# A change to a kernel

A Trainium2 kernel in raw Bass. Each change is traced through the code before it is run; then its result is given, and at the end why.

## The inputs

The reference program's inputs, by name, type and shape:

~~~text
L0_attn_inp: float32 [1, 1024, 256]
L0_attn_rms_w: float32 [256]
L0_attn_w_qkv: float32 [256, 6144]
L0_attn_k_pos: float32 [32, 64, 64]
L0_attn_v_pos: float32 [32, 64, 64]
L0_attn_kc_w: float32 [32, 64, 64, 64]
L0_attn_kc_b: float32 [32, 64]
L0_attn_vc_w: float32 [32, 64, 64, 64]
L0_attn_vc_b: float32 [32, 64]
L0_attn_mem_kv: float32 [2, 32, 4, 64]
L0_attn_w_comb: float32 [256, 96]
L0_attn_b_comb: float32 [96]
L0_attn_w_out: float32 [2048, 256]
L0_ffn_w1: float32 [1024, 256]
L0_ffn_b1: float32 [1024]
L0_ffn_w2: float32 [256, 1024]
L0_ffn_b2: float32 [256]
~~~

## The kernel

This version passes the check below. Parts that the changes do not touch are left out, as marked.

~~~python
from contextlib import ExitStack
import concourse.bass as bass
from concourse import mybir
F32 = mybir.dt.float32
F32R = mybir.dt.float32r
ALU = mybir.AluOpType
ACT = mybir.ActivationFunctionType
AX = mybir.AxisListType
P = 128
S, DIM, H, DH = 1024, 256, 32, 64
W = 128
CBS = 64
NB = S // CBS
T = S // P
KT = DIM // P
NP = H // 2
DFF = 1024
FT = DFF // P
SCALE = DH ** -0.5
NEG = -1e30
LN_EPS, RMS_EPS, Q_EPS = 1e-5, 1.1920929e-07, 1e-8
WARM = 18
ROUND = 1.5 * 2 ** 23
PRO_ITEMS = ([f"{n}{j}" for n in ("xr", "pos") for j in range(4)] + ["k0", "k1", "v0", "v1"]
             + [f"xn{j}" for j in range(4)] + ["t0", "t1", "g0", "g1"]
             + [f"{n}{j}" for n in ("w1", "w2") for j in range(4)])
FFN_ITEMS = [f"h{g}_{f}" for g in range(2) for f in range(FT)]
FFN_OUT = [f"f{g}_{j}" for g in range(2) for j in range(2)]
ORDER = PRO_ITEMS + [x for g in range(2) for x in FFN_ITEMS[g * FT:(g + 1) * FT] + FFN_OUT[g * 2:g * 2 + 2]] + ["q0", "q1"]
RING0 = len(ORDER)
PAIR_ITEMS = ["k0", "k1", "v0", "v1", "q0", "q1", "c0", "c1", "t0", "t1"]
RING_PER_PAIR = len(PAIR_ITEMS)
assert RING0 % 2 == 0 and all(int(x[-1]) % 2 == n % 2 for n, x in enumerate(ORDER))
def layer(nc, inp, rms_w, w_qkv, k_pos, v_pos, kc_w, kc_b, vc_w, vc_b, w_comb, b_comb, w_out,
          w1, b1, w2, b2, out):
    with ExitStack() as ctx:
        def sb(name, shape, dtype=F32, at=ctx):
            return at.enter_context(nc.sbuf_tensor(name, shape, dtype))
        def sem(name):
            return ctx.enter_context(nc.semaphore(name))
# ... lines 41 to 49 left out
            g_h = sb("g_h", [P, FT, 512], F32R, at=early)
            g_l = sb("g_l", [P, FT, 512], F32R, at=early)
        conv_w = [sb(f"conv_w{s}", [P, 2, DH, CBS]) for s in (1, 0)][::-1]
        proj_w = [sb(f"proj_w{s}", [P, KT, 3, P]) for s in range(2)]
        out_w = [sb(f"out_w{s}", [P, DIM]) for s in range(2)]
        conv_b = [sb(f"conv_b{s}", [P, P]) for s in range(2)]
        with ExitStack() as early:
            xn_h = sb("xn_h", [P, KT, S], F32R, at=early)
            xn_l = sb("xn_l", [P, KT, S], F32R, at=early)
        kqv1 = sb("kqv1", [P, 4, S])
        kz = [[sb(f"kz{s}{h}", [P, S]) for h in range(2)] for s in range(1)]
        kz.append([kqv1[:, 0], kqv1[:, 1]])
        q_T = [sb("q_T0", [P, S]), kqv1[:, 2]]
        v_T = sb("v_T", [P, S])
        v_tok = [sb("v_tok0", [P, T, P]), kqv1[:, 3].rearrange("p (t n) -> p t n", t=T)]
        kvb = sb("kvb", [P, CBS, 64])
        s_neg = sb("s_neg", [P, 2, 2, 2 * W])
        with ExitStack() as early:
            xr_xn = sb("xr_xn", [P, T, DIM], at=early)
            xr_T = sb("xr_T", [P, KT, S], at=early)
        with ExitStack() as early:
            w1_T = sb("w1_T", [P, KT, DFF], F32R, at=early)
            w2_T = sb("w2_T", [P, FT, DIM], F32R, at=early)
        prob = sb("prob", [P, 4, 2, 2 * W])
        turned_o = sb("turned_o", [P, 2, 2, 4 * P])
        prob_T = turned_o[:, 0].rearrange("p a (c n) -> p a c n", c=4)
        o_T = turned_o[:, 1]
        ncol = sb("ncol", [P, T, 2])
        lsum = sb("lsum", [P, T, 2])
        rinv = sb("rinv", [P, T, 2])
        rloc = sb("rloc", [P, T, 2])
        gate_p = sb("gate_p", [P, 2, T, 2])
        gate = sb("gate", [P, NP, 2, T, 2])
# ... lines 83 to 120 left out
        bank = [ctx.enter_context(nc.psum_tensor(f"bank{n}", [P, 512], F32)) for n in range(8)]
        ring, p_conv, p_sim, p_pt, p_o, p_y = bank[0:2], bank[2], bank[3:5], bank[5], bank[6], bank[7]
# ... lines 123 to 131 left out
        consts = sem("consts")
# ... lines 133 to 139 left out
        filled = [sem(f"ring_filled{n}") for n in range(2)]
# ... lines 141 to 145 left out
        w_split = sem("w_split")
        xr_T_ready, x_split = sem("xr_T_ready"), [sem(f"x_split{n}") for n in range(2)]
        xn_h_ready, gh_ready, g_split = sem("xn_h_ready"), sem("gh_ready"), sem("g_split")
        cchain, lchain = sem("cchain"), sem("lchain")
        sim_done, sim_read, exp_done = sem("sim_done"), sem("sim_read"), sem("exp_done")
        r_ready, p_ready, pt_done, pt_evac = sem("r_ready"), sem("p_ready"), sem("pt_done"), sem("pt_evac")
        pv_done, o_evac, y_done, y_added = sem("pv_done"), sem("o_evac"), sem("y_done"), sem("y_added")
        step_begun, split_begun = sem("step_begun"), sem("split_begun")
        stored = sem("stored")
        FREE_SIM, FREE_EXP, FREE_PT, FREE_PV, FREE_Y, FREE_BANK = 2, 4, 4, 2, 3, 1
        def wait_filled(eng, k):
            eng.wait_ge(filled[k % 2], k // 2 + 1)
        def pro(name):
            return ORDER.index(name)
        class Pair:
            def __init__(self, i, s):
                self.i, self.s, self.p = i, s, i * 2 + s
                self.nxt = None if s == -1 else (1 - s)
                self.nxt_use = i + s
            def ordinal_last(self, name):
                return self.p * (RING_PER_PAIR // 2) + (RING0 // 2 + 1)
            def ordinal(self, name):
                return self.p * (RING_PER_PAIR // 2) + (RING0 // 2 + PAIR_ITEMS.index(name) // 2 + 1)
        def ring_wait_free(pe, b, ordinal):
            pe.wait_ge(emptied[b], ordinal - 1)
        block = ctx.enter_context(nc.Block())
        @block.sync
        def _(sp):
            def load_proj(q, s):
                for kt in range(KT):
                    sp.dma_start(proj_w[s][:, kt], w_qkv[kt * P:(kt + 1) * P].rearrange("c (j n) -> c j n", j=3)[:, :, bass.ds(q * P, P)]).then_inc(proj_in[s], 16)
            def load_conv(q, s):
                for kv, src in enumerate((kc_w, vc_w)):
                    for h in range(2):
                        sp.dma_start(conv_w[s][64 * h:64 * h + 64, kv],
                                     src[bass.ds(q * 2 + h, 1)].rearrange("a o i t -> (a i) o t")).then_inc(conv_in[s], 16)
            def load_bias(q, s):
                for kv, src in enumerate((kc_b, vc_b)):
                    for h in range(2):
                        r = 32 * kv + 16 * h
                        sp.dma_start(conv_b[s][r:r + 16, 64 * kv:64 * kv + 64],
                                     src[bass.ds(q * 2 + h, 1)].broadcast_to([16, DH])).then_inc(bias_in[s], 16)
            def load_outw(q, s):
                sp.dma_start(out_w[s][:], w_out[bass.ds(q * P, P)]).then_inc(outw_in[s], 16)
            for g in range(4):
                sp.dma_start(acc[:, 2 * g:2 * g + 2], inp[0, 256 * g:256 * g + 256].rearrange("(b p) c -> p b c", p=P)).then_inc(x_in[g], 16)
            sp.dma_start(rms_c[:], rms_w.rearrange("(k p) -> p k", p=P), allow_slow_non_contiguous=True).then_inc(rms_in, 16)
            load_proj(0, 0)
            for n, src in enumerate((k_pos, v_pos)):
                sp.dma_start(pos_raw[64 * n:64 * n + 64], src.rearrange("h t d -> t h d")).then_inc(pos_in, 16)
            sp.dma_start(w1_s, w1.rearrange("(j p) c -> p j c", p=P)).then_inc(w12_in, 16)
            sp.dma_start(w2_s, w2.rearrange("(j p) f -> p j f", p=P)).then_inc(w12_in, 16)
# ... lines 198 to 210 left out
            def pair(i, s):
                p = i * 2 + s
                sp.wait_ge(filled[1], p * (RING_PER_PAIR // 2) + (RING0 // 2 - 2))
                load_proj(p + 2, s)
                sp.wait_ge(conv_evac, p + 1)
                load_conv(p + 2, s)
                load_bias(p + 2, s)
                sp.wait_ge(y_done, p * 4 + (FREE_Y + 4))
                load_outw(p + 2, s)
# ... lines 220 to 222 left out
            for m in range(4):
                sp.wait_ge(y_added, 4 * (NP - 1) + m + 1 + FREE_BANK)
                sp.dma_start(out[0, 256 * m:256 * m + 256].rearrange("(b p) c -> p b c", p=P),
                             acc[:, 2 * m:2 * m + 2]).then_inc(stored, 16)
            sp.wait_ge(stored, 64)
        @block.gpsimd
        def _(pool):
            n = [0]
            def link(ins):
                n[0] += 1
                ins.then_inc(pch, 1)
                pool.wait_ge(pch, n[0])
# ... lines 235 to 242 left out
            link(pool.memset(ones[:], 1.0))
            def split_weights(slot, use, q):
                split_high(slot, use, 0)
                split_high(slot, use, 1)
                split_low(slot, q, 0)
                split_low(slot, q, 1)
            def split_high(slot, use, kt):
                if kt == 0:
                    pool.wait_ge(proj_in[slot], (use + 1) * 32)
                    pool.sem_inc(split_begun, 1)
                pool.tensor_copy(out=pw_h[:, kt], in_=proj_w[slot][:, kt]).then_inc(w_split, 1)
            def split_low(slot, q, kt):
                pool.wait_ge(w_split, q * 4 + (kt + 2))
                pool.tensor_tensor(out=pw_l[:, kt], in0=proj_w[slot][:, kt], in1=pw_h[:, kt], op=ALU.subtract).then_inc(w_split, 1)
                if kt == KT - 1:
                    pool.wait_ge(w_split, q * 4 + 4)
            link(pool.memset(kvb[:], 0.0))
            link(pool.memset(kz[0][0][64:128], 0.0))
            link(pool.memset(kz[0][1][0:64], 0.0))
            pool.sem_inc(consts, 1)
            split_weights(0, 0, 0)
            pool.wait_ge(xr_T_ready, 4)
            for b in range(2):
                pool.wait_ge(emptied[b], pro(f"xr{2 + b}") // 2 + 1)
            for kt in range(KT):
                pool.tensor_tensor(out=xr_l[:, kt, 512:1024], in0=xr_T[:, kt, 512:1024], in1=xr_h[:, kt, 512:1024],
                                   op=ALU.subtract).then_inc(x_split[1], 1)
            link(pool.memset(mask_l[:], 0.0))
# ... lines 271 to 287 left out
            link(pool.tensor_copy(out=cv_bd[:], in_=cv_f[:]))
            pool.tensor_copy(out=pc_T[:].rearrange("p (b n) -> p b n", b=T), in_=cv_f[:].unsqueeze(1).broadcast_to([P, T, P])).then_inc(consts, 1)
            pool.sem_inc(sim_read, FREE_SIM)
            pool.sem_inc(exp_done, FREE_EXP)
            pool.sem_inc(pt_done, FREE_PT)
            pool.sem_inc(pv_done, FREE_PV)
            pool.sem_inc(y_done, FREE_Y)
            for bank_free in (pt_evac, o_evac, y_added):
                pool.sem_inc(bank_free, FREE_BANK)
            def build(q, slot, kv):
                for h in range(2):
                    r = slice(64 * h, 64 * h + 64)
                    src = (kz[slot][h] if kv == 0 else v_T)[r, 0:512].rearrange("p (n t) -> p t n", t=CBS)
                    pos = pos_T[r, bass.ds(q, 1), kv].rearrange("p a t -> p (a t)").unsqueeze(2).broadcast_to([64, CBS, NB // 2])
                    c = 32 * kv + 16 * h
                    pool.tensor_tensor(out=kvb[r, :, c:c + NB // 2], in0=src, in1=pos, op=ALU.add).then_inc(bd_ready, 1)
                    pool.wait_ge(bd_ready, q * 4 + (2 * kv + h + 1))
            pool.wait_ge(emptied[0], pro("v0") // 2 + 1)
            pool.wait_ge(emptied[1], pro("pos3") // 2 + 1)
            build(0, 0, 0)
            build(0, 0, 1)
            pool.wait_ge(small_in, 64)
            pool.wait_ge(xn_ready, T)
            b2b = b2_r[:].unsqueeze(1).broadcast_to([P, 2, DIM])
            for m in range(4):
                pool.tensor_tensor(out=acc[:, 2 * m:2 * m + 2], in0=acc[:, 2 * m:2 * m + 2], in1=b2b, op=ALU.add).then_inc(b2_added, 1)
            pool.wait_ge(b2_added, 4)
            pool.wait_ge(filled[1], pro("q1") // 2 + 1)
            split_weights(1, 0, 1)
            for b in range(2):
                pool.wait_ge(filled[b], pro(f"h1_{FT - 2 + b}") // 2 + 1)
            link(pool.memset(kz[1][0][64:128], 0.0))
            link(pool.memset(kz[1][1][0:64], 0.0))
            pool.sem_inc(consts, 1)
            def pair(i, s, prep, split):
                pr = Pair(i, s)
                def scale(b):
                    lo = 0 if b else W
                    pool.wait_ge(r_ready, pr.p * T + (b + 1))
                    pool.tensor_tensor(out=prob[:, b % 4, :, lo:], in0=prob[:, b % 4, :, lo:],
                                       in1=rloc[:, b].unsqueeze(2).broadcast_to([P, 2, 2 * W - lo]), op=ALU.mult).then_inc(p_ready, 1)
                scale(0)
                if prep:
                    pool.wait_ge(conv_done, pr.p + 1)
                    pool.wait_ge(emptied[0], pr.ordinal("k0"))
                    build(pr.p + 1, pr.nxt, 0)
                    pool.wait_ge(emptied[0], pr.ordinal("v0"))
                    build(pr.p + 1, pr.nxt, 1)
                for b in range(1, T):
                    scale(b)
                    if split and b == 2:
                        pool.wait_ge(filled[1], pr.ordinal("q1"))
                    if split and b in (2, 3):
                        split_high(s, i + 1, b - 2)
                    if split and b in (4, 5):
                        split_low(s, pr.p + 2, b - 4)
# ... lines 344 to 349 left out
        def _(pe):
            def item_pro(name, fn):
                k = pro(name)
                if k >= 2:
                    pe.wait_ge(emptied[k % 2], k // 2)
                fn(ring[k % 2]).then_inc(filled[k % 2], 1)
            def tr4(blocks):
                def f(ps):
                    for j, a in enumerate(blocks):
                        w = a.shape[0]
                        last = pe.transpose(ps[:, j * w:(j + 1) * w], a, ident[0:w, 0:w])
                    return last
                return f
            def project(j, half):
                def f(ps):
                    parts = [(w, x, kt) for kt in range(KT) for w, x in ((pw_h, xr_h), (pw_l, xr_h), (pw_h, xr_l))]
                    for n, (w, x, kt) in enumerate(parts):
                        last = pe.matmul(ps[:], w[:, kt, j, :], x[:, kt, half * 512:half * 512 + 512],
                                         start=(n == 0), stop=(n == len(parts) - 1))
                    return last
                return f
            def v_back(half):
                return tr4([v_T[:, (4 * half + j) * P:(4 * half + j + 1) * P] for j in range(4)])
            def conv(slot, t0, t1):
                for t in range(t0, t1):
                    g = 64 * (t % 2)
                    last = pe.matmul(p_conv[g:g + 64, 0:128], kvb[:, t, :],
                                     conv_w[slot][:, :, :, t].rearrange("p a o -> p (a o)"),
                                     start=(t < 2), stop=(t >= CBS - 2), skip_group_check=True)
                return last
# ... lines 380 to 406 left out
                def f(ps, g=g):
                    for j in range(4):
                        for kt in range(KT):
                            last = pe.matmul(ps[:, j * 96:(j + 1) * 96], xr_T[:, kt, (4 * g + j) * P:(4 * g + j + 1) * P],
                                             wcomb[:, kt], start=(kt == 0), stop=(kt == KT - 1))
                    return last
# ... lines 413 to 420 left out
            for g in range(2):
                for b in range(2):
                    pe.wait_ge(emptied[b], pro(f"w2{2 + b}") // 2 + 1)
                for ft in range(FT):
                    def f(ps, g=g, ft=ft):
                        for kt in range(KT):
                            for x in (xn_h, xn_l):
                                last = pe.matmul(ps[:], w1_T[:, kt, ft * P:(ft + 1) * P], x[:, kt, g * 512:g * 512 + 512],
                                                 start=(kt == 0 and x is xn_h), stop=(kt == KT - 1 and x is xn_l))
                        return last
                    item_pro(f"h{g}_{ft}", f)
                for j in range(2):
                    def f(ps, g=g, j=j):
                        for m in range(2):
                            for ft in range(FT):
                                if j == m == 0:
                                    pe.wait_ge(g_split, FT * g + ft + 1)
                                for x in (g_h, g_l):
                                    last = pe.matmul(ps[:, m * DIM:(m + 1) * DIM], x[:, ft, (2 * j + m) * P:(2 * j + m + 1) * P],
                                                     w2_T[:, ft], start=(ft == 0 and x is g_h), stop=(ft == FT - 1 and x is g_l))
                        return last
                    item_pro(f"f{g}_{j}", f)
            for half in range(2):
                item_pro(f"q{half}", project(0, half))
            pe.wait_ge(bd_ready, 4)
            pe.wait_ge(bd2_ready, 4)
            pe.wait_ge(conv_in[0], 64)
            conv(0, 0, CBS).then_inc(conv_done, 1)
            def sim(p, s, b):
                if b == 1:
                    pe.wait_ge(y_added, p * 4 + FREE_BANK)
                pe.wait_ge(sim_read, p * T + (b + 1))
                lo = (b - 1) * W if b else 0
                for h in range(2):
                    last = pe.matmul(p_sim[b % 2][:, h * 256 + (0 if b else W):(h + 1) * 256], q_T[s][:, b * P:(b + 1) * P],
                                     kz[s][h][:, lo:(b + 1) * W], start=True, stop=True)
                last.then_inc(sim_done, 1)
            def pair(i, s, prep):
                pr = Pair(i, s)
                p, nx = pr.p, pr.nxt
                def item(name, fn):
                    b = int(name[1])
                    ring_wait_free(pe, b, pr.ordinal(name) if prep else pr.ordinal_last(name))
                    fn(ring[b]).then_inc(filled[b], 1)
                def turn_probs(b):
                    pe.wait_ge(p_ready, p * T + (b + 1))
                    pe.wait_ge(pt_evac, p * T + (b + FREE_BANK))
                    for h in range(2):
                        for c in range(0 if b else 1, 2):
                            last = pe.transpose(p_pt[:, (2 * h + c) * P:(2 * h + c + 1) * P],
                                                prob[:, b % 4, h, c * W:(c + 1) * W], ident[:])
                    last.then_inc(pt_done, 1)
                def pv(b):
                    pe.wait_ge(pt_evac, p * T + (b + 1 + FREE_BANK))
                    for c in range(0 if b else 1, 2):
                        for h in range(2):
                            last = pe.matmul(p_o[64 * h:64 * h + 64, (b % 4) * P:(b % 4 + 1) * P],
                                             v_tok[s][:, b - 1 + c, 64 * h:64 * h + 64], prob_T[:, b % 2, 2 * h + c, :],
                                             start=False, stop=True, skip_group_check=True)
                    last.then_inc(pv_done, 1)
                def comp_out(half):
                    pe.wait_ge(emptied[half], pr.ordinal(f"c{half}") if prep else pr.ordinal_last(f"c{half}"))
                    pe.wait_ge(o_evac, p * 2 + (half + FREE_BANK))
                    pe.matmul(p_o[:], cv_bd[:], pc_T[:, half * 512:half * 512 + 512], start=True, stop=False,
                              skip_group_check=True)
                def y(j):
                    half = j // 2
                    if j % 2 == 0:
                        pe.wait_ge(o_evac, p * 2 + (half + 1 + FREE_BANK))
                        pe.wait_ge(outw_in[s], (i + 1) * 16)
                    bank_y = p_y
                    if j < 3:
                        pe.wait_ge(y_added, p * 4 + (j + FREE_BANK))
                    else:
                        pe.wait_ge(sim_read, p * T + (T + FREE_SIM))
                        bank_y = p_sim[1]
                    for m in range(2):
                        c = (2 * (j % 2) + m) * P
                        last = pe.matmul(bank_y[:, m * DIM:(m + 1) * DIM], o_T[:, half, c:c + P], out_w[s][:], start=True, stop=True)
                    last.then_inc(y_done, 1)
                pe.wait_ge(conv_evac, p + 1)
                for h in range(2):
                    pe.matmul(ck_ps[64 * h:64 * h + 64, 16 * h:16 * h + 16], conv_s[:, 0:64], sel[:, 16 * h:16 * h + 16],
                              start=True, stop=True, skip_group_check=True)
                pe.matmul(cv_ps, sel_v[:].rearrange("p a b -> p (a b)"), conv_s[:, 64:128], start=True, stop=True,
                          skip_group_check=True).then_inc(sel_done, 1)
                if prep:
                    pe.wait_ge(w_split, p * 4 + 8)
                    item("k0", project(1, 0))
                    item("k1", project(1, 1))
                pe.wait_ge(ckcv, p + 1)
                pe.wait_ge(pt_evac, p * T + FREE_BANK)
                for g in range(4):
                    last = pe.matmul(p_pt[32 * g:32 * g + 32, 0:256], ck_bd[:], q_T[s][:, g * 256:(g + 1) * 256],
                                     start=True, stop=True, skip_group_check=True)
                last.then_inc(csT_done, 1)
                sim(p, s, 1)
                pe.wait_ge(csT_evac, p + 1)
                for j in range(2):
                    last = pe.transpose(p_conv[:, 256 + j * P:256 + (j + 1) * P], cs_T[:, j * P:(j + 1) * P], ident[:])
                last.then_inc(csim_done, 1)
                if prep:
# ... lines 523 to 530 left out
                    def f(ps, half=half):
                        for j in range(4):
                            last = pe.transpose(ps[0:96, j * P:(j + 1) * P],
                                                c_p[:, 4 * half + j].rearrange("p a n -> p (a n)").bitcast(F32), ident[:])
                        return last
# ... lines 536 to 538 left out
                for b in range(T):
# ... lines 540 to 543 left out
                    if prep:
                        if b == 0:
                            for half in range(2):
                                pe.wait_ge(emptied[half], pr.ordinal(f"v{half}"))
                                item(f"t{half}", v_back(half))
                        else:
                            if b == 1:
                                pe.wait_ge(bd_ready, p * 4 + 8)
                                pe.wait_ge(bd2_ready, p * 4 + 8)
                                pe.wait_ge(conv_in[nx], (pr.nxt_use + 1) * 64)
                                pe.wait_ge(csim_read, p + 1)
                            conv(nx, 8 * (b - 1), 8 * b)
                    if b == 4:
                        comp_out(1)
                    pv(b)
                    if b in (5, 6):
                        y(b - 5)
                if prep:
                    conv(nx, 56, CBS).then_inc(conv_done, 1)
                    sim(p + 1, nx, 0)
                y(2)
                y(3)
            pe.wait_ge(consts, 5)
            for b in range(2):
                pe.wait_ge(emptied[b], pro(f"q{b}") // 2 + 1)
            sim(0, 0, 0)
            with pe.Fori(0, NP // 2 - 1) as i:
                pair(i, 0, True)
                pair(i, 1, True)
            pair(NP // 2 - 1, 0, True)
            pair(NP // 2 - 1, 1, False)
        @block.scalar
        def _(act):
            def item_pro(name):
                k = pro(name)
                assert k % 2 == 0
                act.wait_ge(filled[0], k // 2 + 1)
                return ring[0]
            def take(name, slot, ps):
                if name == "k0":
                    act.copy(kz[slot][0][0:64, 0:512], ps[0:64, :])
                    return act.copy(kz[slot][1][64:128, 0:512], ps[64:128, :])
                if name == "v0":
                    return act.copy(v_T[:, 0:512], ps[:])
                if name == "q0":
                    return act.mul(q_T[slot][:, 0:512], ps[:], SCALE)
                if name == "t0":
                    return act.copy(v_tok[slot][:, 0:4].rearrange("p b n -> p (b n)"), ps[:])
                return act.copy(pc_T[0:96, 0:512], ps[0:96, :])
            def load_table(func):
                act.activation(unused[:, 0:1], unused[:, 1:2], func)
            act.wait_ge(consts, 1)
            load_table(ACT.Sqrt)
            for r in range(2):
# ... lines 598 to 604 left out
            for m in range(4):
                wait_filled(act, pro(f"pos{m}"))
                act.copy(pos_T[:, 4 * m:4 * m + 4].rearrange("p a b c -> p (a b c)"), ring[m % 2][:]).then_inc(emptied[m % 2], 1)
            def abs_sums(n, w_s):
                act.wait_ge(w12_in, 32)
                for half in range(2):
                    part = w_s[:, 4 * half:4 * half + 4] if n == 0 else w_s[:, half:half + 1]
                    if n + half:
                        act.wait_ge(wabs, 2 * n + half)
                    act.activation(w_abs.rearrange("p (a b) -> p a b", a=part.shape[1]), part, ACT.Abs,
                                   accum_out=wstat[:, 4 + 2 * n + half:5 + 2 * n + half]).then_inc(wabs, 1)
            act.wait_ge(consts, 3)
            abs_sums(0, w1_s)
            take("k0", 0, item_pro("k0")).then_inc(emptied[0], 1)
            abs_sums(1, w2_s)
            take("v0", 0, item_pro("v0")).then_inc(emptied[0], 1)
            for kt in range(KT):
                for half in range(2):
                    wait_filled(act, pro(f"xn{2 * kt + half}"))
                    act.copy(xn_h[:, kt, 512 * half:512 * half + 512], ring[half][:]).then_inc(xn_h_ready, 1)
            take("t0", 0, item_pro("t0")).then_inc(emptied[0], 1)
            ps = item_pro("g0")
            act.copy(sig[:, 0:4].rearrange("p b n -> p (b n)"), ps[:, 0:384]).then_inc(emptied[0], 1)
            load_table(ACT.Gelu)
            for kt in range(KT):
# ... lines 630 to 635 left out
            for g in range(2):
                for ft in range(FT):
# ... lines 638 to 640 left out
                    if n >= 4:
                        act.wait_ge(g_split, n - 3)
                    act.activation(g_f[ft % 4], ring[k % 2][:], ACT.Gelu, bias=b1_c[:, ft:ft + 1]).then_inc(emptied[k % 2], 1)
                    if ft % 2 == 0:
                        act.wait_ge(emptied[0], k // 2 + 1)
                        act.copy(g_h[:, ft], g_f[ft % 4]).then_inc(gh_ready, 1)
            take("q0", 0, item_pro("q0")).then_inc(emptied[0], 1)
            act.wait_ge(glog, 1)
            act.activation(sig[:], sig[:], ACT.Exp, scale=-1.0).then_inc(gexp, 1)
            def exps(p, b):
                lo = 0 if b else W
                act.wait_ge(sim_read, p * T + (b + 1 + FREE_SIM))
                act.wait_ge(pt_done, p * T + (b + 1))
                for h in range(2):
                    act.activation(prob[:, b % 4, h, lo:], s_neg[:, b % 2, h, lo:], ACT.Exp, bias=ncol[:, b, h:h + 1],
                                   scale=-1.0, accum_out=lsum[:, b, h:h + 1]).then_inc(exp_done, 1)
            def pair(i, s, prep):
                pr = Pair(i, s)
                p = pr.p
                def evac(name):
                    act.wait_ge(filled[0], pr.ordinal(name) if prep else pr.ordinal_last(name))
                    take(name, s if name == "c0" else pr.nxt, ring[0]).then_inc(emptied[0], 1)
                def second_half(name):
                    act.wait_ge(filled[1], pr.ordinal(name))
                    if name == "k1":
                        act.wait_ge(bd2_ready, p * 4 + 6)
                        act.copy(kz[pr.nxt][0][0:64, 512:1024], ring[1][0:64, :])
                        last = act.copy(kz[pr.nxt][1][64:128, 512:1024], ring[1][64:128, :])
                    elif name == "v1":
                        last = act.copy(v_T[:, 512:1024], ring[1][:])
                    else:
                        last = act.mul(q_T[pr.nxt][:, 512:1024], ring[1][:], SCALE)
                    last.then_inc(emptied[1], 1)
                if prep:
                    evac("k0")
                act.wait_ge(csT_done, p + 1)
                act.copy(cs_T[:], p_pt[:, 0:256]).then_inc(csT_evac, 1)
                if prep:
                    second_half("k1")
                if prep:
                    evac("v0")
                act.wait_ge(cs_ready, p + 1)
                act.activation(c_e[:], c_s[:], ACT.Exp).then_inc(ce_ready, 1)
                if prep:
                    second_half("v1")
                exps(p, 1)
                if prep:
                    evac("q0")
                    second_half("q1")
                evac("c0")
                for b in range(T):
                    act.wait_ge(pt_done, p * T + (b + 1 + FREE_PT))
                    act.wait_ge(pv_done, p * T + (b - 1 + FREE_PV))
                    turned = p_pt[:].rearrange("p (a n) -> p a n", a=4)
                    which = slice(0, 4) if b else slice(1, 4, 2)
                    act.copy(prob_T[:, b % 2, which], turned[:, which]).then_inc(pt_evac, 1)
                    if b + 2 < T:
                        exps(p, b + 2)
                    if b == 0 and prep:
                        evac("t0")
                if prep:
                    exps(p + 1, 0)
            act.wait_ge(consts, 5)
            exps(0, 0)
            with act.Fori(0, NP // 2 - 1) as i:
                load_table(ACT.Exp)
                pair(i, 0, True)
                pair(i, 1, True)
            pair(NP // 2 - 1, 0, True)
            pair(NP // 2 - 1, 1, False)
        @block.vector
        def _(dve):
            n = [0]
            def link(ins):
                n[0] += 1
                ins.then_inc(dch, 1)
                dve.wait_ge(dch, n[0])
            def item_pro(name):
                k = pro(name)
                dve.wait_ge(filled[k % 2], k // 2 + 1)
                return ring[k % 2]
            for b in range(T):
# ... lines 723 to 729 left out
            var = mv[:, :, 1]
            dve.tensor_scalar(stat[:, 2], var, LN_EPS, None, ALU.add).then_inc(rt_in, 1)
            dve.wait_ge(rt_out, 1)
            link(dve.reciprocal(stat[:, 6], stat[:, 4]))
            link(dve.tensor_tensor(out=stat[:, 0], in0=stat[:, 6], in1=stat[:, 6], op=ALU.mult))
            link(dve.tensor_tensor(out=stat[:, 1], in0=stat[:, 0], in1=var, op=ALU.mult))
            dve.tensor_scalar(stat[:, 3], stat[:, 1], RMS_EPS, None, ALU.add).then_inc(rt_in, 1)
            dve.wait_ge(rt_out, 2)
            link(dve.reciprocal(stat[:, 7], stat[:, 5]))
            link(dve.tensor_tensor(out=stat[:, 0], in0=stat[:, 7], in1=stat[:, 6], op=ALU.mult))
            for b in range(T):
                dve.tensor_scalar(xr[:, b], acc[:, b], mv[:, b, 0:1], stat[:, 0, b:b + 1], ALU.subtract, ALU.mult).then_inc(xr_ready, 1)
            def take(name, slot, ps):
                if name == "k1":
                    dve.tensor_copy(kz[slot][0][0:64, 512:1024], ps[0:64, :])
                    return dve.tensor_copy(kz[slot][1][64:128, 512:1024], ps[64:128, :])
                if name == "v1":
                    return dve.tensor_copy(v_T[:, 512:1024], ps[:])
                if name == "q1":
                    return dve.tensor_scalar(q_T[slot][:, 512:1024], ps[:], SCALE, None, ALU.mult)
                if name == "t1":
                    return dve.tensor_copy(v_tok[slot][:, 4:8].rearrange("p b n -> p (b n)"), ps[:])
                return dve.tensor_copy(pc_T[0:96, 512:1024], ps[0:96, :])
            def build(q, kv, ps):
                for h in range(2):
                    r = slice(64 * h, 64 * h + 64)
                    pos = pos_T[r, bass.ds(q, 1), kv].rearrange("p a t -> p (a t)").unsqueeze(2).broadcast_to([64, CBS, NB // 2])
                    c = 32 * kv + 16 * h + NB // 2
                    dve.tensor_tensor(out=kvb[r, :, c:c + NB // 2], in0=ps[r, :].rearrange("p (n t) -> p t n", t=CBS),
                                      in1=pos, op=ALU.add).then_inc(bd2_ready, 1)
            dve.wait_ge(rms_in, 16)
            for kt in range(KT):
# ... lines 762 to 765 left out
            for b in range(2):
                dve.wait_ge(emptied[b], pro(f"xr{2 + b}") // 2 + 1)
            for kt in range(KT):
                dve.tensor_tensor(out=xr_l[:, kt, 0:512], in0=xr_T[:, kt, 0:512], in1=xr_h[:, kt, 0:512],
                                  op=ALU.subtract).then_inc(x_split[0], 1)
            for b in range(T):
                dve.tensor_scalar(xc[:, b], acc[:, b], mv[:, b, 0:1], stat[:, 6, b:b + 1], ALU.subtract, ALU.mult).then_inc(xn_ready, 1)
            dve.wait_ge(consts, 3)
            for half in range(2):
                dve.wait_ge(emptied[half], pro(f"pos{2 + half}") // 2 + 1)
            def prep0(name):
                ps = item_pro(name)
                if name in ("k1", "v1"):
                    build(0, int(name == "v1"), ps)
                take(name, 0, ps).then_inc(emptied[1], 1)
            prep0("k1")
            dve.wait_ge(wabs, 4)
            for j in range(2):
                dve.tensor_tensor(out=wstat[:, j:j + 1], in0=wstat[:, 4 + 2 * j:5 + 2 * j], in1=wstat[:, 5 + 2 * j:6 + 2 * j],
                                  op=ALU.add).then_inc(wsum, 1)
            prep0("v1")
            dve.wait_ge(wtot, 1)
# ... lines 788 to 795 left out
            def ternary(n_w, w_s):
                dve.wait_ge(wscale, 1)
                link(dve.tensor_scalar(w_s, w_s, wstat[:, 8 + n_w:9 + n_w], 1.0, ALU.mult, ALU.min))
                dve.tensor_scalar(w_s, w_s, -1.0, ROUND, ALU.max, ALU.add).then_inc(wq_ready, 1)
# ... lines 800 to 808 left out
            for kt in range(KT):
                ps = item_pro(f"w1{2 * kt + 1}")
                dve.tensor_scalar(w1_T[:, kt, 512:1024], ps[:], -ROUND, None, ALU.add).then_inc(emptied[1], 1)
            for m in (1, 3):
                ps = item_pro(f"w2{m}")
                dve.tensor_scalar(w2_T[:, 2 * m:2 * m + 2].rearrange("p f e -> p (f e)"), ps[:], -ROUND, None, ALU.add).then_inc(emptied[1], 1)
            dve.wait_ge(b2_added, 4)
            for g in range(2):
                for ft in range(FT):
                    n_h = FT * g + ft
                    dve.wait_ge(emptied[ft % 2], pro(f"h{g}_{ft}") // 2 + 1)
                    if ft % 2:
                        link(dve.tensor_copy(g_h[:, ft], g_f[ft % 4]))
# ... lines 822 to 824 left out
                for j in range(2):
                    ps = item_pro(f"f{g}_{j}")
                    a = acc[:, 4 * g + 2 * j:4 * g + 2 * j + 2].rearrange("p b c -> p (b c)")
                    dve.tensor_tensor(out=a, in0=a, in1=ps[:], op=ALU.add).then_inc(emptied[pro(f"f{g}_{j}") % 2], 1)
            def conv_out(q, slot, use):
                dve.wait_ge(conv_done, q + 1)
                dve.wait_ge(bias_in[slot], (use + 1) * 64)
                dve.tensor_tensor(out=conv_s[:], in0=p_conv[:, 0:128], in1=conv_b[slot][:], op=ALU.add).then_inc(conv_evac, 1)
            prep0("q1")
            dve.wait_ge(gexp, 1)
            link(dve.tensor_scalar(sig[:], sig[:], 1.0, None, ALU.add))
            link(dve.reciprocal(sig[:], sig[:]))
            sg = sig[:].rearrange("p b (q h k) -> p q b h k", h=2, k=3)
            dve.tensor_tensor(out=gate[:, :, 0], in0=sg[:, :, :, :, 0], in1=sg[:, :, :, :, 1], op=ALU.add).then_inc(gates, 1)
            dve.tensor_copy(gate[:, :, 1], sg[:, :, :, :, 2]).then_inc(gates, 1)
            conv_out(0, 0, 0)
            dve.wait_ge(gates, 2)
            CCHAIN, LCHAIN = 9, 8
            def scores(p, b):
                c0 = 0 if b else 1
                dve.wait_ge(sim_done, p * T + (b + 1))
                dve.wait_ge(exp_done, (p * T + b) * 2 + 2)
                dve.sem_inc(step_begun, 1)
                for h in range(2):
                    ins = dve.tensor_tensor_reduce(
                        out=s_neg[:, b % 2, h, c0 * W:].rearrange("p (c j) -> p c j", j=W),
                        in0=p_sim[b % 2][:, h * 256 + c0 * W:(h + 1) * 256].rearrange("p (c j) -> p c j", j=W),
                        in1=mask_l[:, c0:], scale=-1.0, scalar=-NEG * 2, op0=ALU.add, op1=ALU.min,
                        accum_out=ncol[:, b, h:h + 1])
                ins.then_inc(sim_read, 1)
            def pair(i, s, prep):
                pr = Pair(i, s)
                p = pr.p
                c, l = [0], [0]
                def link_c(ins):
                    c[0] += 1
                    ins.then_inc(cchain, 1)
                    dve.wait_ge(cchain, p * CCHAIN + c[0])
                def build_half(name):
                    if name == "k1":
                        dve.wait_ge(filled[1], pr.ordinal(name))
                        build(p + 1, 0, ring[1])
                    else:
                        dve.wait_ge(emptied[1], pr.ordinal(name))
                        build(p + 1, 1, v_T[:, 512:1024])
                def evac(name):
                    dve.wait_ge(filled[1], pr.ordinal(name) if prep else pr.ordinal_last(name))
                    take(name, s if name == "c1" else pr.nxt, ring[1]).then_inc(emptied[1], 1)
                def row_scale(b):
                    l[0] += 1
                    dve.wait_ge(exp_done, (p * T + b) * 2 + (2 + FREE_EXP))
                    dve.reciprocal(rinv[:, b], lsum[:, b]).then_inc(lchain, 1)
                    dve.wait_ge(lchain, p * LCHAIN + l[0])
                    dve.tensor_tensor(out=rloc[:, b], in0=rinv[:, b], in1=gate_p[:, 0, b], op=ALU.mult).then_inc(r_ready, 1)
                def y_add(j):
                    dve.wait_ge(y_done, p * 4 + (j + 1 + FREE_Y))
                    dve.wait_ge(y_added, p * 4 + (j + FREE_BANK))
                    a = acc[:, 2 * j:2 * j + 2].rearrange("p b c -> p (b c)")
                    dve.tensor_tensor(out=a, in0=a, in1=(p_y if j < 3 else p_sim[1])[:], op=ALU.add).then_inc(y_added, 1)
                def o_out(half):
                    dve.wait_ge(pv_done, p * T + (4 * half + 4 + FREE_PV))
                    dve.wait_ge(y_done, p * 4 + (2 * half - 2 + FREE_Y))
                    dve.tensor_copy(o_T[:, half], p_o[:]).then_inc(o_evac, 1)
                dve.wait_ge(sel_done, p + 1)
                for h in range(2):
                    dve.tensor_copy(ck_bd[64 * h:64 * h + 64, 16 * h:16 * h + 16], ck_ps[64 * h:64 * h + 64, 16 * h:16 * h + 16])
                link_c(dve.tensor_tensor(out=cv_f[0:96].rearrange("p (h o) -> p h o", h=2), in0=cv_ps.unsqueeze(1).broadcast_to([96, 2, DH]),
                                         in1=block_m[0:96], op=ALU.mult))
# ... lines 893 to 899 left out
                dve.wait_ge(csim_done, p + 1)
                dve.tensor_tensor(out=c_s[:], in0=csim_ps, in1=mask_c[:].unsqueeze(2).broadcast_to([P, T, 2, NB]), op=ALU.add).then_inc(csim_read, 1)
                dve.wait_ge(csim_read, p + 1)
                cs2 = c_s[:].rearrange("p b h n -> p (b h) n")
# ... lines 904 to 926 left out
                    if b in (6, 7):
                        y_add(b - 6)
                o_out(1)
                if prep:
                    conv_out(p + 1, pr.nxt, pr.nxt_use)
                    scores(p + 1, 0)
                y_add(2)
                y_add(3)
                assert c[0] == CCHAIN and l[0] == LCHAIN, (c, l)
            dve.wait_ge(consts, 5)
            scores(0, 0)
            with dve.Fori(0, NP // 2 - 1) as i:
                pair(i, 0, True)
                pair(i, 1, True)
            pair(NP // 2 - 1, 0, True)
            pair(NP // 2 - 1, 1, False)
_INS = ["L0_attn_inp", "L0_attn_rms_w", "L0_attn_w_qkv", "L0_attn_k_pos", "L0_attn_v_pos", "L0_attn_kc_w",
        "L0_attn_kc_b", "L0_attn_vc_w", "L0_attn_vc_b", "L0_attn_w_comb", "L0_attn_b_comb", "L0_attn_w_out",
        "L0_ffn_w1", "L0_ffn_b1", "L0_ffn_w2", "L0_ffn_b2"]
def kernel(**inputs):
# ... lines 947 to 952 left out
    for name in _INS:
        a = _np.ascontiguousarray(inputs[name])
        arrays[f"in_{name}_dram"] = a
        args.append(nc.dram_tensor(f"in_{name}_dram", a.shape, _mybir.dt.from_np(a.dtype), kind="ExternalInput").ap())
    args.append(nc.dram_tensor("out_0_dram", (1, S, DIM), F32, kind="ExternalOutput").ap())
# ... lines 958 to 961 left out
~~~

## The check

Each version is built for the chip and then run in the instruction-level simulator with its race detector on. The run must end, and the outputs must be finite and agree with the reference within bounds. A version can fail by a data race, a semaphore race, a deadlock, NaN or inf, wrong values, a read of memory that it has not written, or a refusal by the build. The simulator fills memory that was never written with NaN and refuses most reads of bytes that still belong to an earlier tile. The race detector takes semaphore waits and drains, with what follows from them, as order. Queue order serves between TensorE's matmuls and transposes, except in the row-tile case below; on another engine it does not order a compute instruction's write after an earlier compute instruction's read, whatever the distance. It also counts as data races, when nothing orders them, two engines on one PSUM bank and 32-partition quadrant, reads included; two matmuls from different row tiles of one tiling mode into one bank and quadrant; and two Pool instructions in which different Q7 cores both read or both write the same 16 partitions, the cores being counted from each operand's start partition. A wait on an engine's compute instruction covers its earlier compute instructions. Most reads of SBUF or PSUM bytes last written under another tensor's name are refused, padding included.

## Change 1, to the kernel above

~~~diff
--- before.py
+++ after.py
@@ -56,12 +56,12 @@
         with ExitStack() as early:
             xn_h = sb("xn_h", [P, KT, S], F32R, at=early)
             xn_l = sb("xn_l", [P, KT, S], F32R, at=early)
-        kqv1 = sb("kqv1", [P, 4, S])
-        kz = [[sb(f"kz{s}{h}", [P, S]) for h in range(2)] for s in range(1)]
-        kz.append([kqv1[:, 0], kqv1[:, 1]])
-        q_T = [sb("q_T0", [P, S]), kqv1[:, 2]]
+        kqv1 = sb("kqv1", [P, 3, S])
+        prob = sb("prob", [P, 4, 2, 2 * W])
+        k_T = [sb("k_T0", [P, S]), kqv1[:, 0]]
+        q_T = [sb("q_T0", [P, S]), kqv1[:, 1]]
         v_T = sb("v_T", [P, S])
-        v_tok = [sb("v_tok0", [P, T, P]), kqv1[:, 3].rearrange("p (t n) -> p t n", t=T)]
+        v_tok = [sb("v_tok0", [P, T, P]), kqv1[:, 2].rearrange("p (t n) -> p t n", t=T)]
         kvb = sb("kvb", [P, CBS, 64])
         s_neg = sb("s_neg", [P, 2, 2, 2 * W])
         with ExitStack() as early:
@@ -70,7 +70,6 @@
         with ExitStack() as early:
             w1_T = sb("w1_T", [P, KT, DFF], F32R, at=early)
             w2_T = sb("w2_T", [P, FT, DIM], F32R, at=early)
-        prob = sb("prob", [P, 4, 2, 2 * W])
         turned_o = sb("turned_o", [P, 2, 2, 4 * P])
         prob_T = turned_o[:, 0].rearrange("p a (c n) -> p a c n", c=4)
         o_T = turned_o[:, 1]
@@ -152,7 +151,7 @@
         pv_done, o_evac, y_done, y_added = sem("pv_done"), sem("o_evac"), sem("y_done"), sem("y_added")
         step_begun, split_begun = sem("step_begun"), sem("split_begun")
         stored = sem("stored")
-        FREE_SIM, FREE_EXP, FREE_PT, FREE_PV, FREE_Y, FREE_BANK = 2, 4, 4, 2, 3, 1
+        FREE_SIM, FREE_EXP, FREE_PT, FREE_PV, FREE_Y, FREE_BANK = 1, 4, 4, 2, 3, 1
         def wait_filled(eng, k):
             eng.wait_ge(filled[k % 2], k // 2 + 1)
         def pro(name):
@@ -257,8 +256,6 @@
                 if kt == KT - 1:
                     pool.wait_ge(w_split, q * 4 + 4)
             link(pool.memset(kvb[:], 0.0))
-            link(pool.memset(kz[0][0][64:128], 0.0))
-            link(pool.memset(kz[0][1][0:64], 0.0))
             pool.sem_inc(consts, 1)
             split_weights(0, 0, 0)
             pool.wait_ge(xr_T_ready, 4)
@@ -297,7 +294,7 @@
             def build(q, slot, kv):
                 for h in range(2):
                     r = slice(64 * h, 64 * h + 64)
-                    src = (kz[slot][h] if kv == 0 else v_T)[r, 0:512].rearrange("p (n t) -> p t n", t=CBS)
+                    src = (k_T[slot] if kv == 0 else v_T)[r, 0:512].rearrange("p (n t) -> p t n", t=CBS)
                     pos = pos_T[r, bass.ds(q, 1), kv].rearrange("p a t -> p (a t)").unsqueeze(2).broadcast_to([64, CBS, NB // 2])
                     c = 32 * kv + 16 * h
                     pool.tensor_tensor(out=kvb[r, :, c:c + NB // 2], in0=src, in1=pos, op=ALU.add).then_inc(bd_ready, 1)
@@ -314,11 +311,6 @@
             pool.wait_ge(b2_added, 4)
             pool.wait_ge(filled[1], pro("q1") // 2 + 1)
             split_weights(1, 0, 1)
-            for b in range(2):
-                pool.wait_ge(filled[b], pro(f"h1_{FT - 2 + b}") // 2 + 1)
-            link(pool.memset(kz[1][0][64:128], 0.0))
-            link(pool.memset(kz[1][1][0:64], 0.0))
-            pool.sem_inc(consts, 1)
             def pair(i, s, prep, split):
                 pr = Pair(i, s)
                 def scale(b):
@@ -447,13 +439,12 @@
             pe.wait_ge(conv_in[0], 64)
             conv(0, 0, CBS).then_inc(conv_done, 1)
             def sim(p, s, b):
-                if b == 1:
-                    pe.wait_ge(y_added, p * 4 + FREE_BANK)
                 pe.wait_ge(sim_read, p * T + (b + 1))
                 lo = (b - 1) * W if b else 0
                 for h in range(2):
-                    last = pe.matmul(p_sim[b % 2][:, h * 256 + (0 if b else W):(h + 1) * 256], q_T[s][:, b * P:(b + 1) * P],
-                                     kz[s][h][:, lo:(b + 1) * W], start=True, stop=True)
+                    r = slice(64 * h, 64 * h + 64)
+                    last = pe.matmul(p_sim[h][:, (0 if b else W):256], q_T[s][r, b * P:(b + 1) * P],
+                                     k_T[s][r, lo:(b + 1) * W], start=True, stop=True, skip_group_check=True)
                 last.then_inc(sim_done, 1)
             def pair(i, s, prep):
                 pr = Pair(i, s)
@@ -492,8 +483,8 @@
                     if j < 3:
                         pe.wait_ge(y_added, p * 4 + (j + FREE_BANK))
                     else:
-                        pe.wait_ge(sim_read, p * T + (T + FREE_SIM))
-                        bank_y = p_sim[1]
+                        pe.wait_ge(pt_evac, p * T + (T + FREE_BANK))
+                        bank_y = p_pt
                     for m in range(2):
                         c = (2 * (j % 2) + m) * P
                         last = pe.matmul(bank_y[:, m * DIM:(m + 1) * DIM], o_T[:, half, c:c + P], out_w[s][:], start=True, stop=True)
@@ -510,6 +501,7 @@
                     item("k1", project(1, 1))
                 pe.wait_ge(ckcv, p + 1)
                 pe.wait_ge(pt_evac, p * T + FREE_BANK)
+                pe.wait_ge(y_added, p * 4 + FREE_BANK)
                 for g in range(4):
                     last = pe.matmul(p_pt[32 * g:32 * g + 32, 0:256], ck_bd[:], q_T[s][:, g * 256:(g + 1) * 256],
                                      start=True, stop=True, skip_group_check=True)
@@ -563,7 +555,7 @@
                     sim(p + 1, nx, 0)
                 y(2)
                 y(3)
-            pe.wait_ge(consts, 5)
+            pe.wait_ge(consts, 4)
             for b in range(2):
                 pe.wait_ge(emptied[b], pro(f"q{b}") // 2 + 1)
             sim(0, 0, 0)
@@ -581,8 +573,7 @@
                 return ring[0]
             def take(name, slot, ps):
                 if name == "k0":
-                    act.copy(kz[slot][0][0:64, 0:512], ps[0:64, :])
-                    return act.copy(kz[slot][1][64:128, 0:512], ps[64:128, :])
+                    return act.copy(k_T[slot][:, 0:512], ps[:])
                 if name == "v0":
                     return act.copy(v_T[:, 0:512], ps[:])
                 if name == "q0":
@@ -664,8 +655,7 @@
                     act.wait_ge(filled[1], pr.ordinal(name))
                     if name == "k1":
                         act.wait_ge(bd2_ready, p * 4 + 6)
-                        act.copy(kz[pr.nxt][0][0:64, 512:1024], ring[1][0:64, :])
-                        last = act.copy(kz[pr.nxt][1][64:128, 512:1024], ring[1][64:128, :])
+                        last = act.copy(k_T[pr.nxt][:, 512:1024], ring[1][:])
                     elif name == "v1":
                         last = act.copy(v_T[:, 512:1024], ring[1][:])
                     else:
@@ -700,7 +690,7 @@
                         evac("t0")
                 if prep:
                     exps(p + 1, 0)
-            act.wait_ge(consts, 5)
+            act.wait_ge(consts, 4)
             exps(0, 0)
             with act.Fori(0, NP // 2 - 1) as i:
                 load_table(ACT.Exp)
@@ -741,8 +731,7 @@
                 dve.tensor_scalar(xr[:, b], acc[:, b], mv[:, b, 0:1], stat[:, 0, b:b + 1], ALU.subtract, ALU.mult).then_inc(xr_ready, 1)
             def take(name, slot, ps):
                 if name == "k1":
-                    dve.tensor_copy(kz[slot][0][0:64, 512:1024], ps[0:64, :])
-                    return dve.tensor_copy(kz[slot][1][64:128, 512:1024], ps[64:128, :])
+                    return dve.tensor_copy(k_T[slot][:, 512:1024], ps[:])
                 if name == "v1":
                     return dve.tensor_copy(v_T[:, 512:1024], ps[:])
                 if name == "q1":
@@ -848,7 +837,7 @@
                 for h in range(2):
                     ins = dve.tensor_tensor_reduce(
                         out=s_neg[:, b % 2, h, c0 * W:].rearrange("p (c j) -> p c j", j=W),
-                        in0=p_sim[b % 2][:, h * 256 + c0 * W:(h + 1) * 256].rearrange("p (c j) -> p c j", j=W),
+                        in0=p_sim[h][:, c0 * W:256].rearrange("p (c j) -> p c j", j=W),
                         in1=mask_l[:, c0:], scale=-1.0, scalar=-NEG * 2, op0=ALU.add, op1=ALU.min,
                         accum_out=ncol[:, b, h:h + 1])
                 ins.then_inc(sim_read, 1)
@@ -880,7 +869,7 @@
                     dve.wait_ge(y_done, p * 4 + (j + 1 + FREE_Y))
                     dve.wait_ge(y_added, p * 4 + (j + FREE_BANK))
                     a = acc[:, 2 * j:2 * j + 2].rearrange("p b c -> p (b c)")
-                    dve.tensor_tensor(out=a, in0=a, in1=(p_y if j < 3 else p_sim[1])[:], op=ALU.add).then_inc(y_added, 1)
+                    dve.tensor_tensor(out=a, in0=a, in1=(p_y if j < 3 else p_pt)[:], op=ALU.add).then_inc(y_added, 1)
                 def o_out(half):
                     dve.wait_ge(pv_done, p * T + (4 * half + 4 + FREE_PV))
                     dve.wait_ge(y_done, p * 4 + (2 * half - 2 + FREE_Y))
@@ -933,7 +922,7 @@
                 y_add(2)
                 y_add(3)
                 assert c[0] == CCHAIN and l[0] == LCHAIN, (c, l)
-            dve.wait_ge(consts, 5)
+            dve.wait_ge(consts, 4)
             scores(0, 0)
             with dve.Fori(0, NP // 2 - 1) as i:
                 pair(i, 0, True)
~~~

### Trace

**1. The hunks.**
- `kqv1` shrinks from `[P,4,S]` to `[P,3,S]`. `prob` moves directly behind it. The zero-padded `kz` tensors become one `k_T` per slot.
- `FREE_SIM` goes from 2 to 1.
- Pool loses four memsets, two `filled` waits and one `consts` increment. `build` reads `k_T`.
- `sim` contracts 64 rows per head, with head h in bank `p_sim[h]`. Its `y_added` wait for b == 1 goes.
- `y(3)` and `y_add(3)` use `p_pt`, guarded by `pt_evac`. The write of `csT` gains a `y_added` wait.
- The final `consts` waits become 4. The k0 and k1 evacuations become single copies. `scores` reads `p_sim[h]`.

**2. SBUF overlay around `kqv1`.** Call the start of `xn_h` A. `xn_h` and `xn_l` are 8 KiB each and end at A+16K. Old `kqv1` covered all 16K. Now it covers A to A+12K, and `prob` (4·2·256·4 = 8192 B) covers A+12K to A+20K. Slots 0 and 1 of `prob` therefore sit on `xn_l[:,1]`.

Does a `prob` write meet a live read of `xn_l`? The readers are the h matmuls, up to h1_7. The first `prob` write is ACT's `exps(0, 0)`. ACT has by then taken q0, which PE issues after every h item, and `exps` also waits on `sim_read`. The wait on `filled[0]` for q0 covers the earlier matmuls.

`k_T[1]`, `q_T[1]` and `v_tok[1]` are first written in pair 0, later still.

**3. Addresses behind that.** Old sum from A to `xr_xn`: 16 + 8 (`kz`) + 4 + 4 + 4 + 16 (`kvb`) + 4 = 56K. New sum: 12 + 8 + 4 + 4 + 4 + 4 + 16 + 4 = 56K. So `xr_xn`, `xr_T`, `w1_T` and `w2_T` keep their base X.

After that base there is a shift. `prob` and `turned_o` used to fill X to X+16K. Now `turned_o` fills X to X+8K, and `ncol` starts at X+8K, which is the old range of `xr_T` and `w2_T`. The printed small tensors take 4·64 + 128 + 2048 = 2432 B.

Is one of them live early? `gate` is written by DVE after `prep0("q1")`, which follows the f matmuls, the last readers of `w2_T`. The `ncol`, `lsum`, `rinv` and `rloc` writes shown are in the pair steps, in `scores` or in `exps`. Those are safe.

The next 5760 B belong to tensors declared in omitted lines 83 to 120. Whether any of them is written in the prologue cannot be read here. This remains open and is not counted as a finding.

**4. `k_T` contents.** Without memsets, is every byte read by `sim` written? k0 writes all 128 partitions of columns 0:512, and k1 writes 512:1024, for both slots. `sim` reads rows 0:64 or 64:128 up to column (b+1)·128. Fully covered.

`build` for the next pair waits `emptied[0]` at k0, which the single ACT copy increments. ACT's k1 copy still waits `bd2_ready` at p·4+6, so DVE has finished with `ring[1]`.

**5. Operand rules of `sim`.** `q_T[s][r]` and `k_T[s][r]` both start at partition 0 or both at 64, a legal row position. At b=0 the output is columns 128:256 against K columns 0:128. At b=3 it is 0:256 against 256:512. At b=7 it is 0:256 against 768:1024. All sizes agree, and 256 fp32 fit a bank.

The two heads are different row tiles. Do they meet in one bank and quadrant? Head 0 always uses bank 3 and head 1 always bank 4. The Trainium skill's page on PSUM names the danger as row tiles sharing a bank; here each row tile owns one. The page on TensorE says matmuls complete in program order, so `last.then_inc(sim_done, 1)` covers both heads.

**6. Single buffering.** Pool gives `sim_read` 1. `sim(0)` needs 1. `sim(1)` needs 2, so `scores(0)` must have ended. `sim(7)` needs 8. `sim(p+1,0)` needs 8(p+1)+1, so all eight scores of pair p are read. `scores` increments on its second reduction, after both banks are read.

`exps` waits p·T+b+1+1, which is exactly this step's `scores`.

Can this lock? `sim(1)` needs `scores(p,0)`, which DVE issues at the end of the previous pair before `y_add(2)`, or before the loop for p=0. `sim(p+1,0)` needs `scores(p,7)`, and DVE's printed tail (`o_out(1)`, `conv_out`, `scores(p+1,0)`) follows its loop. The loop's own `sim` and `scores` positions are partly left out; nothing printed makes a cycle.

**7. `y(3)` in `p_pt`.** It waits `pt_evac` ≥ p·8+9, so ACT has made all eight copies. `pv(7)` already waited p·8+8+1, the same value, so no stall is added. DVE reads `p_pt` after `y_done`.

The next writer shown is `csT` of pair p+1, which now waits `y_added` ≥ 4(p+1)+1, meaning `y_add(3)` has finished. For p=0 the value is 1, which is preset. DVE performs that add before its part of `ckcv`, so the wait cannot cycle.

Does `sel`, which writes `ck_ps` and `cv_ps` earlier, touch `p_pt`? Those views are in omitted lines.

The removed `y_added` wait in `sim` protected `p_sim[1]` from the old `y(3)`. No printed `y` write goes there now, and `csT` precedes `sim(1)` with the wait anyway.

**8. `consts`.** The removed increment was the last, so a final value of 5 becomes 4, now reached by the `pc_T` copy. The `FREE_*` increments come after that copy on Pool. Could an engine use those semaphores before they are preset?

PE has waited `bd_ready` 4, from builds issued after the presets. DVE has waited `b2_added` 4 and `conv_done`. ACT's `exps` needs `sim_read` 2, which takes Pool's 1 plus DVE's increment. Each engine is ordered behind the presets by another wait.

**9. Pool's removed waits.** They were on `filled` for h1_6 and h1_7. The preceding wait on `filled[1]` for q1 is later in PE order, so nothing else loses cover. `link` counts at build time, so fewer links stay consistent.

**10. Weighing.** The printed lines close every hazard. The riskiest new access with visible lines is `y(3)` in `p_pt`, closed by `pe.wait_ge(y_added, p * 4 + FREE_BANK)` before `csT`. The main doubt is the 8 KiB shift of the unseen small tensors onto `xr_T` and `w2_T`, which would show as a race or a refused read. The forecast is a pass, with that reservation.

Verdict before the run: it passes the check (chance of passing: 57 in 100).

### Result

The version passed the check. It also gave the right result on a Trainium2 chip.

## Why change 1 passed

A near version failed with a data race:

~~~text
PsumBankConflict: PSUM bank conflict (core 0): PE WRITE(bank3) and the earlier DVE READ(bank3) both use PSUM bank 3, partitions 0-31, and nothing orders them: the earlier instruction is DVE instruction #137 and engine PE is only synchronized with DVE instructions through #136.
[cut]
~~~

From that version to this one:

~~~diff
--- before.py
+++ after.py
@@ -152,5 +152,5 @@
         step_begun, split_begun = sem("step_begun"), sem("split_begun")
         stored = sem("stored")
-        FREE_SIM, FREE_EXP, FREE_PT, FREE_PV, FREE_Y, FREE_BANK = 2, 4, 4, 2, 3, 1
+        FREE_SIM, FREE_EXP, FREE_PT, FREE_PV, FREE_Y, FREE_BANK = 1, 4, 4, 2, 3, 1
         def wait_filled(eng, k):
             eng.wait_ge(filled[k % 2], k // 2 + 1)
@@ -444,5 +444,5 @@
                 for h in range(2):
                     r = slice(64 * h, 64 * h + 64)
-                    last = pe.matmul(p_sim[h][:, (b % 2) * 256 + (0 if b else W):(b % 2 + 1) * 256], q_T[s][r, b * P:(b + 1) * P],
+                    last = pe.matmul(p_sim[h][:, (0 if b else W):256], q_T[s][r, b * P:(b + 1) * P],
                                      k_T[s][r, lo:(b + 1) * W], start=True, stop=True, skip_group_check=True)
                 last.then_inc(sim_done, 1)
@@ -838,5 +838,5 @@
                     ins = dve.tensor_tensor_reduce(
                         out=s_neg[:, b % 2, h, c0 * W:].rearrange("p (c j) -> p c j", j=W),
-                        in0=p_sim[h][:, (b % 2) * 256 + c0 * W:(b % 2 + 1) * 256].rearrange("p (c j) -> p c j", j=W),
+                        in0=p_sim[h][:, c0 * W:256].rearrange("p (c j) -> p c j", j=W),
                         in1=mask_l[:, c0:], scale=-1.0, scalar=-NEG * 2, op0=ALU.add, op1=ALU.min,
                         accum_out=ncol[:, b, h:h + 1])
~~~

The new layout puts head h in bank `p_sim[h]`, so every step writes and reads both banks. The place most likely to break was the reuse of a bank by the next step. With `FREE_SIM` at 1, `pe.wait_ge(sim_read, p * T + (b + 1))` lets `sim(1)` of pair 0 go only at `sim_read` 2, that is, after `scores(0)`. The increment sits on the head 1 reduction, and a wait on an engine's compute instruction covers its earlier compute instructions, so both banks have been read.

The near version kept `FREE_SIM` at 2 and alternated column halves, `(b % 2) * 256`. There the wait on `sim_read` held `sim(1)` only to the preset, and a later `sim(b)` only to the end of `scores(b - 2)`. Its matmul wrote one half of a bank while the reduction of step b - 1 could be reading the other half. Bank 3 is `p_sim[0]`, which in the printed lines DVE reads only in the head 0 reduction, so #137 is likely that reduction; the message names no line, and which instruction #136 is cannot be read here.

The deciding rule comes from the message and the Trainium skill's page on PSUM: bank and quadrant count, and disjoint columns still collide. The kernel before the change had `FREE_SIM` 2 too, but `p_sim[b % 2]` gave consecutive steps different banks.

The trace in hindsight. The forecast was right. Step 6 decided it: "`sim(1)` needs 2, so `scores(0)` must have ended". That closes the fault the near version shows, although step 10 ranked `y(3)` in `p_pt` as the riskiest access. Step 3 left the 5760 B from lines 83 to 120 open, step 6 the loop's order, and step 7 the place of `ck_ps`; the pass settles those for this run. Two closures leaned on unseen lines: the order of `ckcv` after `y_add(3)` in step 7, and the `consts` count of 4 in step 8.

To carry over. When double-buffered PSUM results move from one bank per step to one bank per head, recount the credits preset on the read semaphore: two column halves of one bank are not two buffers when one engine writes while another reads.
